# A change to a kernel

A Trainium2 kernel in raw Bass. Each change is traced through the code before it is run; then its result is given, and at the end why.

## The inputs

From the reference program:

~~~python
kernel_name = 'mk_gps_d4_gnn_r32_4ba3d9'
~~~

The reference program's inputs, by name, type and shape:

~~~text
x: float32 [3125, 256]
src: int32 [50000]
dst: int32 [50000]
edge_attr_128: float32 [50000, 128]
edge_type_2: int32 [50000]
L0_gnn_W1: float32 [256, 256]
L0_gnn_att_src1: float32 [4, 64]
L0_gnn_att_dst1: float32 [4, 64]
L0_gnn_b1: float32 [256]
L0_gnn_W2: float32 [256, 256]
L0_gnn_att_src2: float32 [4, 64]
L0_gnn_att_dst2: float32 [4, 64]
L0_gnn_b2: float32 [256]
L0_mix_Wq: float32 [256, 256]
L0_mix_bq: float32 [256]
L0_mix_Wk: float32 [256, 256]
L0_mix_bk: float32 [256]
L0_mix_Wv: float32 [256, 256]
L0_mix_bv: float32 [256]
L0_mix_Wfc: float32 [256, 256]
L0_mix_bfc: float32 [256]
L0_ffn_gate_w: float32 [256, 8]
L0_ffn_gate_b: float32 [8]
L0_ffn_W1: float32 [8, 256, 512]
L0_ffn_b1: float32 [8, 512]
L0_ffn_W2: float32 [8, 512, 256]
L0_ffn_b2: float32 [8, 256]
L1_gnn_W1: float32 [256, 256]
L1_gnn_W2: float32 [256, 256]
L1_mix_w_qkv: float32 [256, 768]
L1_mix_b_qkv: float32 [768]
L1_mix_kln_g: float32 [32]
L1_mix_kln_b: float32 [32]
L1_mix_vln_g: float32 [32]
L1_mix_vln_b: float32 [32]
L1_mix_w1: float32 [256, 256]
L1_mix_b1: float32 [256]
L1_mix_w2: float32 [256, 256]
L1_mix_b2: float32 [256]
L1_ffn_gate_w: float32 [256, 8]
L1_ffn_gate_b: float32 [8]
L1_ffn_w1: float32 [8, 256, 1024]
L1_ffn_b1: float32 [8, 1024]
L1_ffn_w2: float32 [8, 1024, 256]
L1_ffn_b2: float32 [8, 256]
L2_gnn_Wn: float32 [256, 256]
L2_gnn_bn: float32 [256]
L2_gnn_We: float32 [256, 128]
L2_gnn_be: float32 [256]
L2_gnn_attn: float32 [1, 1, 256]
L2_mix_W_qkv: float32 [256, 384]
L2_mix_W_out: float32 [128, 256]
L2_mix_b_out: float32 [256]
L2_ffn_gate_w: float32 [256, 16]
L2_ffn_gate_b: float32 [16]
L2_ffn_w1: float32 [16, 256, 512]
L2_ffn_b1: float32 [16, 512]
L2_ffn_w2: float32 [16, 512, 256]
L2_ffn_b2: float32 [16, 256]
L2_ffn_gamma: float32 [256]
L2_ffn_beta: float32 [256]
L3_gnn_Wk: float32 [2, 256, 256]
L3_gnn_Wq: float32 [2, 256, 256]
L3_gnn_Wv: float32 [2, 256, 256]
L3_gnn_Wa: float32 [2, 256, 256]
L3_gnn_Watt: float32 [2, 32, 2, 8, 8]
L3_gnn_Wmsg: float32 [2, 32, 2, 8, 8]
L3_gnn_pri: float32 [2, 32, 2]
L3_gnn_skip: float32 [2]
L3_mix_w_qkv: float32 [1536, 256]
L3_mix_w_out: float32 [256, 512]
L3_mix_b_out: float32 [256]
L3_ffn_router_w: float32 [8, 256]
L3_ffn_w1: float32 [8, 256, 256]
L3_ffn_b1: float32 [8, 256]
L3_ffn_w2: float32 [8, 256, 256]
L3_ffn_b2: float32 [8, 256]
~~~

## The kernel

This version passes the check below. Parts that the changes do not touch are left out, as marked.

~~~python
from contextlib import ExitStack
import concourse.bass as bass
from concourse import mybir
F32 = mybir.dt.float32
BF16 = mybir.dt.bfloat16
I32 = mybir.dt.int32
U32 = mybir.dt.uint32
ALU = mybir.AluOpType
ACT = mybir.ActivationFunctionType
AX = mybir.AxisListType
N, D, E = 3125, 256, 50000
P = 125
# ... lines 13 to 42 left out
    last = count // unroll * unroll
# ... lines 44 to 50 left out
        self.nc, self.ins, self.out = nc, ins, out
# ... lines 52 to 56 left out
        self.core, self.nc, self.name = core, core.nc, name
# ... lines 58 to 69 left out
    def sb(self, name, shape, dt=F32):
        return self.ctx.enter_context(self.nc.sbuf_tensor(f"{self.name}_{name}", shape, dt))
    def psum(self, name, shape, dt=F32):
        return self.ctx.enter_context(self.nc.psum_tensor(f"{self.name}_{name}", shape, dt))
    def sem(self, name):
        self.sems.append(self.nc.alloc_semaphore(f"{self.name}_{name}"))
        return self.sems[-1]
    def block(self):
        return self.ctx.enter_context(self.nc.Block())
def constants(core, keep):
    core.ident = keep.sb("ident", [128, 128])
    core.ones = keep.sb("ones", [128, 128])
    core.tri = keep.sb("tri", [128, 128])
    core.low = keep.sb("low", [128, 128])
    core.iota = keep.sb("iota", [128, 128])
    core.iotap = keep.sb("iotap", [128, 1])
    core.minusp = keep.sb("minusp", [128, 1])
    with Phase(core, "const") as ph:
        made = ph.sem("made")
        block = ph.block()
# ... lines 90 to 102 left out
def sort_edges(core, keep):
    ins = core.ins
    core.e_src = keep.sb("e_src", [128, TE], I32)
    core.e_srct = keep.sb("e_srct", [128, TE], I32)
    core.e_row = keep.sb("e_row", [128, TE])
    core.e_minusrow = keep.sb("e_minusrow", [128, TE])
    core.e_loc = keep.sb("e_loc", [128, TE])
    core.e_first = keep.sb("e_first", [128, TE])
    core.t_dst = keep.sb("t_dst", [104, 4])
    core.t_open = keep.sb("t_open", [104, 4])
    core.e_ee = keep.sb("e_ee", [128, TE])
    core.e_blk = keep.sb("e_blk", [1, TE], I32)
    core.locrow = core.dram("locrow", (TE * 128,))
    core.locrow16 = core.dram("locrow16", (TE * 128,), BF16)
    core.resets = core.dram("resets", (2, TE, 128))
    core.chain = core.dram("chain", (3, 2 * TE))
# ... lines 119 to 158 left out
            tmp = ph.sb("tmp", [128, EC])
# ... lines 160 to 193 left out
            def _(gp):
                gp.memset(pad[:, :, :], 0)
                gp.drain()
                gp.memset(pad[:, :, 1:2], -1).then_inc(padded, 1)
# ... lines 198 to 211 left out
            def _(act):
                for i in range(2):
                    act.wait_ge(turned, i + 1)
                    act.copy(rowsb[:, i, :, :], pt[:, :, :]).then_inc(rows_out, 1)
# ... lines 216 to 258 left out
            def _(sp):
                for g in range(2):
                    load_rows(sp, g, g)
                    load_attr(sp, g, g)
# ... lines 263 to 324 left out
            hot, delta, runs, looked, placed = ph.sem("hot"), ph.sem("delta"), ph.sem("runs"), ph.sem("looked"), ph.sem("placed")
# ... lines 326 to 329 left out
                def load(g, b):
                    if later(g):
                        sp.wait_ge(rows_used, g + 1)
                        sp.nop(nofuse=True)
                        sp.wait_ge(turned_hot, g - 1)
                        sp.nop(nofuse=True)
                        load_rows(sp, g, b)
                        sp.wait_ge(attr_used, g + 1)
                        load_attr(sp, g, b)
# ... lines 339 to 455 left out
    with Phase(core, "cols") as ph:
        R, J = 104, 4
# ... lines 458 to 478 left out
        block = ph.block()
# ... lines 480 to 582 left out
    _, blks = core.nc.values_load_multi_w_load_instructions(
        core.e_blk[0:1, bass.ds(first, n)], engines=[engine], min_val=0, max_val=NT - 1,
        skip_runtime_bounds_check_because="sort_edges counts the blocks up, from 0 to at most NT - 1")
    return blks
def edge_pass(core, name, kind, H, CT, acc, refs, crow, table, idx, look=None, early=None):
    nc = core.nc
    NCH, R, HT = TE // CT, CT * H, CT // 2
    NB = 8 if kind == "ee" else 4
    NM = 2 if kind == "hgt" else 4
    W = table.shape[1]
    F = D if kind == "hgt" else 0
    X = F + D
    WO = D + H + (H if kind == "gat" else 0)
    QT = 1 if kind == "ee" else CT // 4
    LT = BF16 if kind == "gat" else F32
# ... lines 598 to 604 left out
        top = ph.sb("top", [R, 2, 128])
# ... lines 606 to 612 left out
            hot = ph.sb("hot", [128, 2, CT * 128], LT)
# ... lines 614 to 624 left out
        s_mask = [ph.sem(f"mask{b}") for b in range(NM)]
        s_kept = [ph.sem(f"kept{b}") for b in range(4)]
        s_hot, s_found, s_prod, s_raw, s_rows, s_top, s_back, s_x, s_ex, s_msg, s_here, s_out, s_staged, s_added = (
            ph.sem(n) for n in ("hot", "found", "prod", "raw", "rows", "top", "back", "x", "ex", "msg", "here", "out", "staged", "added"))
        block = ph.block()
# ... lines 630 to 882 left out
def edge_join(core, name, H, CT, acc, refs, crow, tops):
    NCH, R, J = TE // CT, CT * H, 4
    WA = D + 2 * H
    WC = WA + (H + 1 if tops else 0)
# ... lines 887 to 892 left out
        part = ph.sb("part", [104, J, WC])
        at = ph.sb("at", [104, NT, J])
        hot = ph.sb("hot", [104, 2, J, P])
        off = ph.sb("off", [104, NT])
        keep = ph.sb("keep", [P, 2])
# ... lines 898 to 900 left out
        loaded, parts_in, sel, scaled, fac_ready, turned, hot_s, out_s, joined = (
            ph.sem(n) for n in ("loaded", "parts_in", "sel", "scaled", "fac_ready", "turned", "hot", "outs", "joined"))
        block = ph.block()
        @block.sync
        def _(sp):
            for i in range(3):
                sp.dma_start(rule[:, i, :], core.chain[i, :].partition_broadcast(H)).then_inc(loaded, 16)
            for j in range(J):
                sp.dma_start(part[:, j, 0:D + H], crow[104 * j:104 * j + 104, :]).then_inc(parts_in, 16)
# ... lines 910 to 928 left out
        def _(act):
            act.wait_ge(scaled, 1)
            act.activation(fac[:, 1:], fwd[:, :], ACT.Exp).then_inc(fac_ready, 1)
# ... lines 932 to 989 left out
def move(core, name, pairs):
    with Phase(core, name) as ph:
        moved = ph.sem("moved")
        block = ph.block()
        @block.sync
        def _(sp):
            with core.nc.allow_non_contiguous_dma(reason="short rows"):
                for dst, src in pairs:
                    sp.dma_start(dst, src).then_inc(moved, 16)
            sp.wait_ge(moved, 16 * len(pairs))
def on_vector(core, name, body):
    with Phase(core, name) as ph:
        block = ph.block()
        @block.vector
        def _(v):
            body(v)
            v.drain()
def on_scalar(core, name, body):
    with Phase(core, name) as ph:
        block = ph.block()
        @block.scalar
        def _(act):
            body(act)
            act.drain()
# ... lines 1014 to 1017 left out
def normalize(core, name, src, dst, G=1, gain=None):
    C = src.shape[2]
    W = C // G
    with Phase(core, name) as ph:
# ... lines 1022 to 1026 left out
        TQ = 5 if C <= 512 else 1
# ... lines 1028 to 1032 left out
        block = ph.block()
# ... lines 1034 to 1072 left out
        def _(act):
            for i in range(NT // TQ if G > 1 else 0):
                act.wait_ge(less, i + 1)
                if i >= 2:
                    act.wait_ge(taken, i - 1)
                act.activation(sq[:, i % 2, :, :], dst[:, i * TQ:(i + 1) * TQ, :], ACT.Square).then_inc(squared, 1)
            act.wait_ge(var, 1)
            act.activation(sd[:, :], ve[:, :], ACT.Sqrt).then_inc(root, 1)
def project(core, name, src, w, M, use, bias=None, table=None):
    mode, dst = use
    cuts = [(c, min(c + 512, M)) for c in range(0, M, 512)]
# ... lines 1084 to 1089 left out
            dst = ph.sb("passing", [P, 4, M])
        s_stored = [ph.sem(f"stored{b}") for b in range(4)]
        s_rows, s_turn, s_xt, s_mm, s_used = ph.sem("rows"), ph.sem("turned"), ph.sem("xt"), ph.sem("mm"), ph.sem("used")
        ptv = pt[:, :, 0:2 * P].rearrange("c b (k p) -> c b k p", k=2)
        block = ph.block()
# ... lines 1095 to 1113 left out
        def _(act):
            def lay(t, b):
                act.wait_ge(s_turn, t + 1)
                if later(t, 4):
                    act.wait_ge(s_mm, t - 3)
                act.copy(xt[:, b, :, :], ptv[:, b % 2, :, :]).then_inc(s_xt, 1)
            each(act, NT, lay, 4, peel=True)
# ... lines 1121 to 1166 left out
    pairs, c = [], 0
    for src in srcs:
# ... lines 1169 to 1175 left out
    pairs, c = [], 0
    for src in srcs:
# ... lines 1178 to 1185 left out
    arow = ph.sb("arow", [128, n * D])
    tmp = ph.sb("tmp", [128, 2, D])
# ... lines 1188 to 1202 left out
def gat(core, name, g, th, x=None, onward=None):
# ... lines 1204 to 1206 left out
        acc = ph.sb("acc", [P, NT, D + 2 * H])
# ... lines 1208 to 1211 left out
def gat_tail(core, name, H, acc, g, x, onward):
    a_s, a_d = g[:, :, D:D + H], g[:, :, D + H:D + 2 * H]
    den, top = acc[:, :, D:D + H], acc[:, :, D + H:D + 2 * H]
    HC, M = D // H, D + 2 * H
# ... lines 1216 to 1220 left out
        s_greatest, s_exp, s_factor, s_scaled, s_sum, s_e, s_y = (
            ph.sem(n) for n in ("greatest", "exp", "factor", "scaled", "sum", "e", "y"))
# ... lines 1223 to 1228 left out
        block = ph.block()
        if onward is not None:
            @block.sync
            def _(sp):
                for t in range(NT):
                    sp.wait_ge(s_take, t + 1)
                    sp.dma_start(table[P * t:P * t + PA, :], g[0:PA, t, 0:table.shape[1]]).then_inc(s_store, 16)
                    sp.dma_start(table[P * t + PA:P * t + P, :], g[PA:P, t, 0:table.shape[1]]).then_inc(s_store, 16)
                sp.wait_ge(s_store, 32 * NT)
# ... lines 1238 to 1327 left out
def gram(core, name, kv, K, left, right, out, sums=None):
    C = K // 128
# ... lines 1330 to 1332 left out
        acc = ph.psum("acc", [128, 512])
        ones = ph.psum("ones", [128, 512])
        s_st, s_mm, s_all = ph.sem("st"), ph.sem("mm"), ph.sem("all")
        block = ph.block()
# ... lines 1337 to 1361 left out
def normed_gram(core, name, src, w, K, W, g):
    C, G, Y = K // 128, 2 * K // W, 6
    cuts = [(c, c + 512) for c in range(0, 2 * K, 512)]
# ... lines 1365 to 1373 left out
        acc = ph.psum("acc", [128, 512])
        s_w, s_turn, s_xt, s_mm, s_y, s_sq, s_ve, s_sd, s_ln, s_gram = (
            ph.sem(n) for n in ("w", "turn", "xt", "mm", "y", "sq", "ve", "sd", "ln", "gram"))
        block = ph.block()
# ... lines 1378 to 1454 left out
def head_mask(core, name, mask, W, scale):
    B = 128 // W
# ... lines 1457 to 1460 left out
        block = ph.block()
        @block.gpsimd
        def _(gp):
            gp.memset(a[:, :], scale).then_inc(s, 1)
            gp.wait_ge(s, 1)
            gp.affine_select(out=b[:, :].rearrange("p (b w) -> p b w", b=B), in_=a[:, :].rearrange("p (b w) -> p b w", b=B),
                             compare_op=ALU.is_ge, fill=0.0, base=0, pattern=[[-W, B], [0, W]], channel_multiplier=1).then_inc(s, 1)
            gp.wait_ge(s, 2)
            gp.affine_select(out=mask[:, :].rearrange("p (b w) -> p b w", b=B), in_=b[:, :].rearrange("p (b w) -> p b w", b=B),
                             compare_op=ALU.is_ge, fill=0.0, base=W - 1, pattern=[[W, B], [0, W]], channel_multiplier=-1)
def chain(core, name, steps):
    with Phase(core, name) as ph:
        acc = ph.psum("acc", [128, 512])
        mm_s, out_s = ph.sem("mm"), ph.sem("out")
        block = ph.block()
        @block.tensor
        def _(pe):
            for i, (to, col, terms, add) in enumerate(steps):
                if i:
                    pe.wait_ge(out_s, i)
                o = acc[0:to.shape[0], 0:to.shape[1]]
                for j, (lhs, rhs) in enumerate(terms):
                    mm = pe.matmul(o, lhs, rhs, start=(j == 0), stop=(j == len(terms) - 1))
                mm.then_inc(mm_s, 1)
# ... lines 1485 to 1499 left out
        top = ph.sb("top", [P, W])
        one = ph.sb("one", [W, 1])
        wide = ph.sb("wide", [W, P])
# ... lines 1503 to 1506 left out
        block = ph.block()
        @block.tensor
        def _(pe):
            pe.wait_ge(s_v, 1)
            pe.transpose(pa[0:W, 0:P], top[:, :], core.ident[0:P, 0:P]).then_inc(s_p, 1)
            pe.wait_ge(s_v, 2)
            pe.transpose(pb[0:P, 0:W], wide[:, :], core.ident[0:W, 0:W]).then_inc(s_p, 1)
# ... lines 1514 to 1526 left out
def linear_mix(core, hold, name, src, K, W, scale, kv_w, q_t, out_w, kv_b=None, q_b=None, out_b=None, prepare=None, sums=False, normed=False):
    C = K // 128
    a, cvec = hold
    with Phase(core, f"{name}_kvs") as pk:
        g = pk.sb("g", [128, C, 128])
        m2 = pk.sb("m2", [128, C, D])
        mask = pk.sb("mask", [128, 128])
# ... lines 1534 to 1537 left out
        pairs = [(qt[:, :, :], q_t.rearrange("(c p) i -> p c i", p=128))]
# ... lines 1539 to 1576 left out
        on_vector(core, f"{name}_masked", masked)
        steps = []
        if out_w is not None:
            steps += [(m2[:, c, :], rsm[:, 0:1] if sums else None, [(g[:, c, :], wo[:, c, :])], None) for c in range(C)]
        steps += [(a[:, i, :], None, [(qt[:, c, 128 * i:128 * i + 128], m2[:, c, :]) for c in range(C)], None) for i in range(2)]
        if q_b is not None:
# ... lines 1583 to 1593 stand in the diff
    kept_xt = onward.get("xt") if wide else None
    passing = onward.get("passing", 0) if wide else 0
    of, s_of = xn if norm else x, None
    mixed = part["acc"] if part else xn
    B0, B1 = (1, 1) if part and wide else (2, 2)
    last_on_vector = onward.get("last") if wide else None
    gain = fetch.get("gain") if fetch else None
    finite = fetch.get("finite") if fetch else False
    TOP = fetch["TOP"] if fetch else 0
    NB = 8
    with Phase(core, name) as ph:
# ... lines 1605 to 1608 left out
        s_eps, s_load, s_x, s_var, s_sd, s_xn = (ph.sem(n) for n in ("eps", "load", "x", "var", "sd", "xn"))
        s_turn, s_xt, s_mm, s_take, s_out = (ph.sem(n) for n in ("turn", "xt", "mm", "take", "out"))
# ... lines 1611 to 1625 left out
        if fetch:
            y = ph.sb("y", [P, NB, TOP, D])
            s_in = [ph.sem(f"in{b}") for b in range(NB)]
# ... lines 1629 to 1638 left out
        if square is not None:
            p_square = ph.psum("p_square", [128, 2, 512])
            s_square = ph.sem("square")
        block = ph.block()
        def xt_of(t):
            return xt1[:, t, :, :] if kept_xt is not None else xt1[:, t % 2, :, :]
        @block.sync
        def _(sp):
# ... lines 1647 to 1652 stand in the diff
            for i in range(NT + 5):
                t = i
                if t < NT and part and back is not None:
                    if t >= 4:
                        sp.wait_ge(s_x, t - 3)
                    sp.dma_start(back[0:PA, t % 4, :], part["back"][P * t:P * t + PA, :]).then_inc(s_back[t % 4], 16)
                    sp.dma_start(back[PA:P, t % 4, :], part["back"][P * t + PA:P * t + P, :]).then_inc(s_back[t % 4], 16)
                if t < NT and out is not None:
                    sp.wait_ge(s_x, t + 1)
                    sp.dma_start(out[P * t:P * t + PA, :], x[0:PA, t, :]).then_inc(s_out, 16)
                    sp.dma_start(out[P * t + PA:P * t + P, :], x[PA:P, t, :]).then_inc(s_out, 16)
                if t < NT and keep is not None:
                    sp.wait_ge(s_xn, t + 1)
                    sp.dma_start(keep[0][P * t:P * t + PA, :], xn[0:PA, t, :]).then_inc(keep[1], 16)
                    sp.dma_start(keep[0][P * t + PA:P * t + P, :], xn[PA:P, t, :]).then_inc(keep[1], 16)
# ... lines 1668 to 1682 left out
            def _(gp):
                for t in range(NT):
                    if t >= NB:
                        gp.wait_ge(s_x, t - NB + 1)
                    for k in range(TOP):
                        gp.indirect_dma_start(y[:, t % NB, k, :], None, fetch["ty"],
                                              bass.IndirectOffsetOnAxis(ap=fetch["pos"][:, t, k:k + 1].bitcast(U32), axis=0)).then_inc(s_in[t % NB], 16)
        if mix or wide:
            @block.tensor
            def _(pe):
                for i in range(NT + 5):
# ... lines 1694 to 1711 left out
                    if wide and 0 <= t < NT:
# ... lines 1713 to 1718 left out
                        if square is not None:
                            for k in range(2):
                                pe.matmul(p_square[:, k, 0:D], of[:, t, 128 * k:128 * k + 128], of[:, t, :],
                                          start=t == 0, stop=t == NT - 1, skip_group_check=True)
                                mm = pe.matmul(p_square[:, k, D:D + 1], of[:, t, 128 * k:128 * k + 128], core.ones[0:P, 0:1],
# ... lines 1724 to 1726 left out
                    if wide and t >= 0:
                        if t == 0 and loads:
                            pe.wait_ge(s_load, 16 * len(loads))
# ... lines 1730 to 1736 stand in the diff
                                mm = pe.matmul(out1[:, t % B1, n, 0:d - c], xt_of(t)[:, k, :], w[:, k, c:d], start=k == 0, stop=k == 1)
                        mm.then_inc(s_mm, 1)
        @block.scalar
        def _(act):
            if norm:
                act.wait_ge(s_eps, 1)
            for i in range(NT + 6):
                t = i
                if mix and t < NT:
# ... lines 1746 to 1748 left out
                    act.copy(xt0[:, t % 2, :, :].rearrange("p k c -> p (k c)"), pt0[:, t % B0, 0:2 * P]).then_inc(s_xt0, 1)
                if gain is not None and t < NT:
                    act.wait_ge(s_var0, t + 1)
                    act.activation(sd[:, 0, t:t + 1], mv[:, 0, t, 1:2], ACT.Sqrt, bias=eps[:, 0:1]).then_inc(s_sd0, 1)
                t = i - 2
                if norm and 0 <= t < NT:
                    act.wait_ge(s_var, t + 1)
                    act.activation(sd[:, 1, t:t + 1], mv[:, 1, t, 1:2], ACT.Sqrt, bias=eps[:, 0:1]).then_inc(s_sd, 1)
                t = i - 3
                if norm and 0 <= t < NT:
                    act.wait_ge(s_shift, t + 1)
                    act.activation(xn[:, t, :], x[:, t, :], ACT.Identity, bias=mv[:, 1, t, 0:1], scale=sd[:, 1, t:t + 1]).then_inc(s_xn, 1)
                t = i - 4
                if wide and 0 <= t < NT:
                    act.wait_ge(s_turn, t + 1)
                    if t >= 2 and kept_xt is None:
                        act.wait_ge(s_mm, t - 1)
                    act.copy(xt_of(t).rearrange("p k c -> p (k c)"), pt1[:, t % 2, 0:2 * P]).then_inc(s_xt, 1)
                t = i - 6
                if passing > 512 and t >= 0:
                    act.wait_ge(s_mm, t + 1)
# ... lines 1770 to 1776 stand in the diff
        def _(v):
            v.memset(eps[:, :], 1e-5)
            if finite:
                for i, val in enumerate((0.0, 1e4, -1e4)):
                    v.memset(lims[:, i:i + 1], val)
            v.drain()
            v.sem_inc(s_eps, 1)
            def fetched(t):
                v.wait_ge(s_in[t % NB], 16 * TOP * (t // NB + 1))
                y0 = y[:, t % NB, 0, :]
                w0 = fetch["w8"][:, t, 0:1]
# ... lines 1788 to 1794 left out
                if TOP == 2:
                    to = y0 if gain is not None or fetch.get("plus") else x[:, t, :]
# ... lines 1797 to 1815 left out
            def scaled(t):
# ... lines 1817 to 1834 left out
            for i in range(NT + 6):
# ... lines 1836 to 1875 left out
                if wide and t >= 0:
                    v.wait_ge(s_mm, t + 1)
                    if t == 0 and loads:
                        v.wait_ge(s_load, 16 * len(loads))
# ... lines 1880 to 1890 stand in the diff
                            o = v.tensor_tensor(dst[:, t, c:d], out1[:, t % B1, n, 0:d - c], bias[:, c:d], ALU.add)
                        else:
                            o = v.tensor_copy(dst[:, t, c:d], out1[:, t % B1, n, 0:d - c])
                    if len(cuts) > 1 or passing:
                        v.drain()
# ... lines 1896 to 1901 stand in the diff
            if square is not None:
# ... lines 1903 to 1909 stand in the diff
    tx = core.dram(f"{name}_tx", (N, D))
    ty = core.dram(f"{name}_ty", (TT * 128, D))
    with Phase(core, name) as ph:
        s_tx = ph.sem("tx")
        w8 = ph.sb("w8", [P, NT, TOP])
        pos = ph.sb("pos", [P, NT, TOP], I32)
        te = ph.sb("te", [1, TT], I32)
        tok = ph.sb("tok", [128, TT], I32)
        with Phase(core, f"{name}_route") as pr:
# ... lines 1919 to 1924 left out
            before = pr.sb("before", [P, NE, NT + 1])
# ... lines 1926 to 1928 left out
            tmp = pr.sb("tmp", [P, NT, NE])
# ... lines 1930 to 2012 left out
                s_mm, s_io = pk.sem("mm"), pk.sem("io")
                block = pk.block()
                @block.gpsimd
                def _(gp):
                    gp.iota(io[:, :], [[1, TT]], 0, 0, allow_small_or_imprecise_dtypes=True)
                    gp.drain()
                    gp.sem_inc(s_io, 1)
                @block.tensor
                def _(pe):
                    pe.matmul(pa[:, 0:NT * NE], core.tri[0:P, 0:P], ohs[:, :, :].rearrange("p t e -> p (t e)"), start=True, stop=False)
                    pe.matmul(pa[:, 0:NT * NE].rearrange("p (t e) -> p t e", e=NE), core.ones[0:P, 0:P], before[:, :, 0:NT].rearrange("p e t -> p t e"), start=False, stop=True)
                    pe.matmul(pb[:, 0:NE], core.ones[0:P, 0:P], before[:, :, NT], start=True, stop=True).then_inc(s_mm, 1)
# ... lines 2025 to 2069 left out
            with Phase(core, f"{name}_invert") as pk:
                NQ, TQ = 5, NT // 5
                low = pk.sb("low", [P, NQ, TQ * TOP, 128], BF16)
                hot = pk.sb("hot", [P, NT * TOP, TT], BF16)
                high = pk.sb("high", [P, NQ, TQ * TOP, 2, TT], BF16)
                ids = pk.sb("ids", [P, NT, 1])
                part = pk.sb("part", [128, 2, TT])
# ... lines 2077 to 2089 stand in the diff
                        for i in range(TQ * TOP):
# ... lines 2091 to 2096 stand in the diff
                    v.tensor_tensor(hot[:, :, :], core.iota[0:P, 0:TT].unsqueeze(1).to_broadcast([P, NT * TOP, TT]),
                                    hi[:, :, :].rearrange("p t k -> p (t k)").unsqueeze(2).to_broadcast([P, NT * TOP, TT]), ALU.is_equal).then_inc(s_high, 1)
                    v.drain()
                    for q in range(NQ):
                        at = lo[:, q * TQ:(q + 1) * TQ, :].rearrange("p t k -> p (t k)")
                        v.tensor_tensor(low[:, q, :, :], core.iota[0:P, :].unsqueeze(1).to_broadcast([P, TQ * TOP, 128]),
# ... lines 2103 to 2107 left out
                        v.sem_inc(s_hot, 1)
                    v.wait_ge(s_mm, 1)
# ... lines 2110 to 2113 left out
        with Phase(core, f"{name}_experts") as pe_:
# ... lines 2115 to 2127 left out
            s_b2 = pe_.sem("b2")
# ... lines 2129 to 2133 left out
            def _(sp):
                def load(t, b):
                    if later(t, 4):
                        sp.wait_ge(s_down, t - 3)
                    e = sp.value_load(te[0:1, bass.ds(t, 1)], min_val=0, max_val=NE - 1)
                    sp.dma_start(w1b[:, b, :, :], w1[bass.ds(e, 1), :, :, :].rearrange("o p k f -> p (o k) f")).then_inc(s_w[b], 16)
                    sp.dma_start(w2b[:, b, :, :], w2[bass.ds(e, 1), :, :, :].rearrange("o p k f -> p (o k) f")).then_inc(s_w[b], 16)
                    sp.dma_start(b1b[:, b, :], b1[bass.ds(e, 1), :, :].rearrange("o p f -> p (o f)")).then_inc(s_w[b], 16)
                each(sp, TT, load, 4, peel=True)
# ... lines 2143 to 2145 left out
            def _(gp):
                def gather(t, b):
                    if later(t, 4):
                        gp.wait_ge(s_turn, t - 3)
                    gp.indirect_dma_start(xg[:, b, :], None, tx, bass.IndirectOffsetOnAxis(ap=tok[:, t:t + 1].bitcast(U32), axis=0)
                                          ).then_inc(s_x[b], 16)
                gp.wait_ge(s_tx, 32 * NT)
                for t in range(TT):
                    gather(t, t % 4)
# ... lines 2155 to 2219 left out
        mask = ph.sb("mask", [128, 128])
# ... lines 2221 to 2235 left out
        block = ph.block()
# ... lines 2237 to 2297 left out
    ins = core.ins
# ... lines 2299 to 2304 left out
            square = pm.sb("square", [128, 2, D + 1])
# ... lines 2306 to 2312 left out
                arow = pf.sb("arow", [128, 2, 2, D])
                tmp = pf.sb("tmp", [128, 2, 2, 2, D])
# ... lines 2315 to 2318 left out
                def _(pe):
                    pe.wait_ge(s_folded, 1)
                    for k in range(2):
                        mm = pe.matmul(p_cols[:, :], core.ones[:, 0:P], w[1][:, k, :], start=k == 0, stop=k == 1)
                    mm.then_inc(s_cols, 1)
# ... lines 2324 to 2359 left out
        after = core.dram("l0_gat2_th", (N, D + 4))
# ... lines 2361 to 2364 left out
    ins = core.ins
# ... lines 2366 to 2368 left out
    ins = core.ins
    o = {"xt": hold.sb("xt", [128, NT, 2, P]), "acc": hold.sb("acc", [P, NT, D]), "wkv": hold.sb("wkv", [128, 2, 512]),
         "bkv": hold.sb("bkv", [P, 512]), "gain": hold.sb("gain", [P, 2, 512]), "qt": hold.sb("qt", [128, 2, D]), "bq": hold.sb("bq", [128, 2]),
         "w1": hold.sb("w1", [128, 2, D]), "w2": hold.sb("w2", [128, 2, D]), "b1": hold.sb("b1", [128, 2]), "b2": hold.sb("b2", [1, D]),
         "mask": hold.sb("mask", [128, 128]), "table": core.dram("l1_table", (N, D))}
# ... lines 2374 to 2401 left out
    acc, table = o["acc"], o["table"]
# ... lines 2403 to 2431 left out
        def _(gp):
            for i in range(NG):
                if i >= RB:
                    gp.wait_ge(s_out, EG * (i - RB + 1))
                for j in range(EG):
                    gp.indirect_dma_start(g[:, i % RB, j, :], None, table,
                                          bass.IndirectOffsetOnAxis(ap=core.e_src[:, i * EG + j:i * EG + j + 1].bitcast(U32), axis=0)).then_inc(s_g[i % RB], 16)
# ... lines 2439 to 2595 left out
def layer1_ffn(core, settle, fetch):
    ins = core.ins
    moe(core, "f1_moe", settle, lambda f: fetch({"finite": True, **f}), 1, 8, 1024, ins["L1_ffn_gate_w"], ins["L1_ffn_gate_b"], ins["L1_ffn_w1"],
        ins["L1_ffn_b1"], ins["L1_ffn_w2"], ins["L1_ffn_b2"], ACT.Relu, "probs", capacity=-(-5 * N // 4 // 8) if (5 * N) % 32 == 0 else 5 * N // 32 + 1)
def open_layer2(core, hold):
    ins = core.ins
    o = {"acc": hold.sb("acc", [P, NT, D + 2]), "table": core.dram("l2_table", (N, D + 2))}
    w = hold.sb("w", [128, 2, 2 * D + 2])
    b = hold.sb("b", [P, D + 2])
# ... lines 2605 to 2615 stand in the diff
    W = 128
    a, cvec = hold
    top = ph.sb("mx_top", [P, W])
    one = ph.sb("mx_one", [W, 1])
    wide = ph.sb("mx_wide", [W, P])
# ... lines 2621 to 2623 left out
    mask = ph.sb("mx_mask", [128, W])
# ... lines 2625 to 2630 left out
    s_in, s_bias, s_half, s_mask = ph.sem("mx_in"), ph.sem("mx_bias"), ph.sem("mx_half"), ph.sem("mx_mask")
    s_top, s_turned, s_wide, s_back, s_less, s_exp = (ph.sem(f"mx_{n}") for n in ("top", "turned", "wide", "back", "less", "exp"))
# ... lines 2633 to 2637 left out
    def on_pool(gp):
        B = W // 32
        gp.memset(half[:, :], scale).then_inc(s_half, 1)
        gp.wait_ge(s_half, 1)
        gp.affine_select(out=gr[:, :].rearrange("p (b w) -> p b w", b=B), in_=half[:, :].rearrange("p (b w) -> p b w", b=B),
                         compare_op=ALU.is_ge, fill=0.0, base=0, pattern=[[-32, B], [0, 32]], channel_multiplier=1).then_inc(s_half, 1)
        gp.wait_ge(s_half, 2)
        gp.affine_select(out=mask[:, :].rearrange("p (b w) -> p b w", b=B), in_=gr[:, :].rearrange("p (b w) -> p b w", b=B),
                         compare_op=ALU.is_ge, fill=0.0, base=31, pattern=[[32, B], [0, 32]], channel_multiplier=-1).then_inc(s_mask, 1)
    def on_tensor(pe):
# ... lines 2648 to 2690 left out
def layer2(core, hold, x, xn, o):
# ... lines 2692 to 2695 left out
    with Phase(core, "l2_gnn") as ph:
# ... lines 2697 to 2701 left out
        def finish(v):
# ... lines 2703 to 2706 left out
            v.tensor_tensor(acc[:, :, 0:D], acc[:, :, 0:D], hs[:, :, :].to_broadcast([P, NT, D]), ALU.mult)
            v.drain()
# ... lines 2709 to 2794 stand in the diff
    H, CT = 32, 4
    table, crow = o["table"][l], core.dram(f"{name}_crow", (TE, D + H))
    with Phase(core, name) as ph:
# ... lines 2798 to 2802 left out
        part = {"acc": acc, "H": H, "den": best[:, :, :], "least": 1e-30, "old": xn if l == 0 else x, "rest": o["alpha"][0:P, l, 1:2],
                "back": o["kept"] if l == 1 else None}
        onward = {"w": o["w"][1], "M": 5 * D, "passing": 4 * D, "dst": o["q"], "table": o["table"][1], "loads": []} if l == 0 else None
# ... lines 2806 to 2817 left out
def build(nc, ins, out, layers=LAYERS, x_in=None):
    core = Core(nc, ins, out)
    last = len(layers)
    with Phase(core, "keep") as keep:
        x = keep.sb("x", [P, NT, D])
        xn = keep.sb("xn", [P, NT, D])
# ... lines 2824 to 2828 left out
            def _(sp):
                sp.dma_start(x[0:PA, :, :], nodes(ins["x"])[0:PA, :, :]).then_inc(s_first, 16)
                sp.dma_start(x[PA:P, :, :], nodes(ins["x"])[PA:P, :, :]).then_inc(s_first, 16)
        sort_edges(core, keep)
        hold = keep.sb("mix_a", [128, 2, D]), keep.sb("mix_c", [P, D])
        def settle(name, source):
            def body(**more):
                renew(core, name, x, xn, **source, **more)
            return body
        def fetch(name, done, opened=None):
            def body(f):
                if opened is not None:
                    renew(core, name, x, xn, fetch=f, onward=opened["onward"], out=opened.get("kept"))
                else:
                    renew(core, name, x, xn, fetch=f, norm=last > done, out=out if last == done else None)
            return body
# ... lines 2845 to 2850 left out
        source = layer0(core, hold, x, xn, s_first)
        if ends(1, source):
            return
        with Phase(core, "l1") as p1:
            o = open_layer1(core, p1) if last > 2 else None
            layer0_ffn(core, settle("f0_in", source), fetch("f0_out", 2, o))
            if last == 2:
                return
            layer1(core, x, xn, o)
        if ends(3, {}):
# ... lines 2861 to 2875 stand in the diff
        if ends(7, source):
            return
        layer3_ffn(core, settle("f3_in", source), fetch("f3_out", 8))
# ... lines 2879 to 2925 left out
~~~

## The check

Each version is built for the chip and then run in the instruction-level simulator with its race detector on. The run must end, and the outputs must be finite and agree with the reference within bounds. A version can fail by a data race, a semaphore race, a deadlock, NaN or inf, wrong values, a read of memory that it has not written, or a refusal by the build. The simulator fills memory that was never written with NaN and refuses most reads of bytes that still belong to an earlier tile.

## Change 1, to the kernel above

~~~diff
--- before.py
+++ after.py
@@ -1583,11 +1583,11 @@
             steps.append((cvec[:, :], None, [(bqs[:, c, :], m2[:, c, :]) for c in range(C)], bo[:, :] if out_b is not None else None))
         chain(core, f"{name}_chain", steps)
     return {"mix": (a, cvec if (q_b is not None or out_b is not None) else None)}
-def renew(core, name, x, xn, mix=None, part=None, fetch=None, norm=True, onward=None, keep=None, out=None, square=None):
+def renew(core, name, x, xn, mix=None, part=None, fetch=None, norm=True, onward=None, keep=None, out=None, square=None, beside=None):
     wide = onward is not None
     M = onward["M"] if wide else 0
-    beside = onward.get("beside", False) if wide else False
-    cuts = [(0, onward["passing"]), (onward["passing"], M)] if beside else [(c, min(c + 512, M)) for c in range(0, M, 512)]
+    twin = onward.get("beside", False) if wide else False
+    cuts = [(0, onward["passing"]), (onward["passing"], M)] if twin else [(c, min(c + 512, M)) for c in range(0, M, 512)]
     loads = onward["loads"] if wide else []
     bias = onward.get("bias") if wide else None
     table = onward.get("table") if wide else None
@@ -1647,6 +1647,8 @@
             with core.nc.allow_non_contiguous_dma(reason="short rows"):
                 for to, src in loads:
                     sp.dma_start(to, src).then_inc(s_load, 16)
+                if beside is not None:
+                    beside["load"](sp)
                 if gain is not None:
                     for to, src in fetch["gain_loads"]:
                         sp.dma_start(to, src).then_inc(s_gain, 16)
@@ -1730,7 +1732,7 @@
                         pe.wait_ge(s_xt, t + 1)
                         if t >= B1:
                             pe.wait_ge(s_take, t - B1 + 1)
-                            if passing > 512 or beside:
+                            if passing > 512 or twin:
                                 pe.wait_ge(s_half, t - B1 + 1)
                         for n, (c, d) in enumerate(cuts):
                             for k in range(2):
@@ -1770,7 +1772,7 @@
                     if t >= 4:
                         act.wait_ge(s_store[t % 4], 32 * (t // 4))
                     act.copy(rows[:, t % 4, 512:passing], out1[:, t % B1, 1, 0:passing - 512]).then_inc(s_half, 1)
-                if beside and t >= 0:
+                if twin and t >= 0:
                     act.wait_ge(s_mm, t + 1)
                     act.copy(dst[:, t, 0:M - passing], out1[:, t % B1, 1, 0:M - passing]).then_inc(s_half, 1)
         @block.vector
@@ -1880,11 +1882,11 @@
                     if passing:
                         if t >= 4:
                             v.wait_ge(s_store[t % 4], 32 * (t // 4))
-                        if beside:
+                        if twin:
                             v.tensor_tensor(rows[:, t % 4, :], out1[:, t % B1, 0, 0:passing], bias[:, 0:passing], ALU.add)
                         else:
                             v.tensor_copy(rows[:, t % 4, 0:min(passing, 512)], out1[:, t % B1, 0, 0:min(passing, 512)])
-                    if passing and not beside:
+                    if passing and not twin:
                         o = v.tensor_copy(dst[:, t, :], out1[:, t % B1, passing // 512, passing % 512:passing % 512 + M - passing])
                     for n, (c, d) in enumerate(cuts if not passing else []):
                         if bias is not None:
@@ -1896,6 +1898,9 @@
                         v.sem_inc(s_take, 1)
                     else:
                         o.then_inc(s_take, 1)
+            if beside is not None and "last" in beside:
+                beside["last"](v)
+                v.drain()
             if last_on_vector is not None:
                 last_on_vector(v)
                 v.drain()
@@ -1903,7 +1908,7 @@
                 v.wait_ge(s_square, NT)
                 v.tensor_copy(square[:, :, :], p_square[:, :, 0:D + 1])
                 v.drain()
-def moe(core, name, settle, fetch, TOP, NE, F, gate_w, gate_b, w1, b1, w2, b2, func, weigh, capacity=None):
+def moe(core, name, settle, fetch, TOP, NE, F, gate_w, gate_b, w1, b1, w2, b2, func, weigh, capacity=None, making=None):
     nc, ins = core.nc, core.ins
     TT = (TOP * N + 127 * NE) // 128
     FC = F // 128
@@ -2077,13 +2082,25 @@
                 p_tok = pk.psum("tok", [128, 512])
                 s_hot, s_mm, s_high, s_rowed = pk.sem("hot"), pk.sem("mm"), pk.sem("high"), pk.sem("rowed")
                 block = pk.block()
+                if making is not None:
+                    p_col = pk.psum("p_col", [128, 512])
+                    p_prod = pk.psum("p_prod", [128, 4, 512])
+                    @block.gpsimd
+                    def _(gp):
+                        making["pool"](gp)
                 @block.scalar
                 def _(act):
+                    if making is not None:
+                        making["act_first"](act, p_col)
                     act.wait_ge(s_high, 1)
                     for q in range(NQ):
                         act.activation(high[:, q, :, 1, :], hot[:, q * TQ * TOP:(q + 1) * TQ * TOP, :], ACT.Copy, scale=core.iotap[0:P, 0:1]).then_inc(s_rowed, 1)
+                    if making is not None:
+                        making["act_last"](act, p_prod)
                 @block.tensor
                 def _(pe):
+                    if making is not None:
+                        making["tensor_first"](pe, p_col)
                     for q in range(NQ):
                         pe.wait_ge(s_hot, q + 1)
                         pe.wait_ge(s_rowed, q + 1)
@@ -2091,6 +2108,8 @@
                             mm = pe.matmul(p_tok[:, 0:2 * TT], low[:, q, i, :], high[:, q, i, :, :].rearrange("p w s -> p (w s)"),
                                            start=q == 0 and i == 0, stop=q == NQ - 1 and i == TQ * TOP - 1)
                     mm.then_inc(s_mm, 1)
+                    if making is not None:
+                        making["tensor"](pe, p_prod)
                 @block.vector
                 def _(v):
                     v.tensor_copy(ids[:, :, 0], core.iota[0:P, 0:NT])
@@ -2605,11 +2624,25 @@
     def count_column(v):
         v.memset(w[:, :, D:D + 1], 0.0)
         v.memset(b[:, D:D + 1], 1.0)
-    on_vector(core, "l2_one", count_column)
-    move(core, "l2_w_in", [(w[:, :, 0:D], ins["L2_gnn_WnT"].rearrange("(k p) m -> p k m", p=128)),
-                           (w[:, :, D + 2:2 * D + 2], ins["L2_mix_kv"].rearrange("(k p) m -> p k m", p=128)),
-                           (b[:, 0:D], ins["L2_gnn_bn"].partition_broadcast(P))])
-    attended(core, hold, "l2_att", w, b, 1, D + 1, ins["L2_gnn_attn"].rearrange("a b c -> (a b c)"))
+    arow = hold.sb("arow", [128, D])
+    tmp = hold.sb("tmp", [128, 2, D])
+    s_in = hold.sem("w_in")
+    def load(sp):
+        sp.dma_start(w[:, :, 0:D], ins["L2_gnn_WnT"].rearrange("(k p) m -> p k m", p=128)).then_inc(s_in, 16)
+        sp.dma_start(w[:, :, D + 2:2 * D + 2], ins["L2_mix_kv"].rearrange("(k p) m -> p k m", p=128)).then_inc(s_in, 16)
+        sp.dma_start(b[:, 0:D], ins["L2_gnn_bn"].partition_broadcast(P)).then_inc(s_in, 16)
+        sp.dma_start(arow[:, :], ins["L2_gnn_attn"].rearrange("a b c -> (a b c)").partition_broadcast(128)).then_inc(s_in, 16)
+    def fold(v):
+        count_column(v)
+        v.wait_ge(s_in, 64)
+        v.tensor_tensor(tmp[:, :, :], w[:, :, 0:D], arow[:, :].unsqueeze(1).to_broadcast([128, 2, D]), ALU.mult)
+        v.drain()
+        v.tensor_reduce(w[:, :, D + 1:D + 2], tmp[:, :, :], AX.X, ALU.add)
+        v.drain()
+        v.tensor_tensor(tmp[0:P, 0, :], b[:, 0:D], arow[0:P, :], ALU.mult)
+        v.drain()
+        v.tensor_reduce(b[:, D + 1:D + 2], tmp[0:P, 0, :], AX.X, ALU.add)
+    o["fold"] = {"load": load, "last": fold}
     o["onward"] = {"w": w, "M": 2 * D + 2, "passing": D + 2, "beside": True, "bias": b, "dst": o["acc"], "table": o["table"], "loads": []}
     return o
 def soft_mix(core, ph, hold, kv, x, scale, q_t, out_w, out_b):
@@ -2709,86 +2742,98 @@
             v.scalar_tensor_tensor(out=x[:, :, :], in0=acc[:, :, 0:D], scalar=0.0, in1=x[:, :, :], op0=ALU.max, op1=ALU.add)
         on_vector(core, "l2_finish", finish)
     return {"mix": (hold[0], None)}
-def layer2_ffn(core, settle, fetch):
+def layer2_ffn(core, settle, fetch, making=None):
     ins = core.ins
     with Phase(core, "f2") as ph:
         gain = ph.sb("gain", [P, 2, D])
         gain_loads = [(gain[:, 0, :], ins["L2_ffn_gamma"].partition_broadcast(P)), (gain[:, 1, :], ins["L2_ffn_beta"].partition_broadcast(P))]
         moe(core, "f2_moe", settle, lambda f: fetch({"gain": gain, "gain_loads": gain_loads, **f}), 2, 16, 512, ins["L2_ffn_gate_w"], ins["L2_ffn_gate_b"],
-            ins["L2_ffn_w1"], ins["L2_ffn_b1"], ins["L2_ffn_w2"], ins["L2_ffn_b2"], ACT.Relu, "top logits")
-def open_layer3(core, hold):
+            ins["L2_ffn_w1"], ins["L2_ffn_b1"], ins["L2_ffn_w2"], ins["L2_ffn_b2"], ACT.Relu, "top logits", making=making)
+def open_layer3(core, hold, brief):
     ins = core.ins
-    o = {"w": [hold.sb(f"w{l}", [128, 2, 5 * D]) for l in range(2)], "wa": [hold.sb(f"wa{l}", [128, 2, D]) for l in range(2)],
+    o = {"w": [None, hold.sb("w1", [128, 2, 5 * D])], "wa": [hold.sb(f"wa{l}", [128, 2, D]) for l in range(2)],
          "alpha": hold.sb("alpha", [128, 2, 2]), "q": hold.sb("q", [P, NT, D]), "kept": core.dram("l3_x", (N, D)),
          "table": [core.dram(f"l3_tkm{l}", (N, 4 * D)) for l in range(2)]}
+    o["w"][0] = brief.sb("w0", [128, 2, 5 * D])
     w, wa, alpha = o["w"], o["wa"], o["alpha"]
-    with Phase(core, "l3_mats") as pm:
-        m8 = pm.sb("m8", [128, 2, 128])
-        tt = pm.sb("tt", [128, 2, 2, 2, 2, 8])
-        wt = pm.sb("wt", [128, 2, 2, 2, D])
-        pri = pm.sb("pri", [16, 2, 4])
-        pcol = pm.sb("pcol", [128, 8])
-        hot = pm.sb("hot", [16, 128])
-        bd = pm.sb("bd", [128, 2, 2, 2, 2, 128])
-        head_mask(core, "l3_m8a", m8[:, 0, :], 8, 8.0 ** -0.5)
-        head_mask(core, "l3_m8b", m8[:, 1, :], 8, 1.0)
-        move(core, "l3_in", [(alpha[:, l, 0:1], ins["L3_gnn_skip"][l:l + 1].partition_broadcast(128)) for l in range(2)]
+    m8 = brief.sb("m8", [128, 2, 128])
+    wide = brief.sb("wide", [128, 2, 2, 128])
+    tt = brief.sb("tt", [128, 2, 2, 2, 2, 8])
+    wt = brief.sb("wt", [128, 2, 2, 2, D])
+    pri = brief.sb("pri", [16, 2, 4])
+    pcol = brief.sb("pcol", [128, 8])
+    hot = brief.sb("hot", [16, 128])
+    bd = brief.sb("bd", [128, 2, 2, 2, 2, 128])
+    s_in, s_wide, s_edge, s_mask, s_hot, s_pcol, s_pcols, s_bd, s_scaled, s_mm, s_out = (
+        brief.sem(n) for n in ("in", "wide", "edge", "mask", "hot", "pcol", "pcols", "bd", "scaled", "mm", "out"))
+    pairs = ([(alpha[:, l, 0:1], ins["L3_gnn_skip"][l:l + 1].partition_broadcast(128)) for l in range(2)]
              + [(pri[:, l, 2 * c:2 * c + 2], ins["L3_gnn_pri"][l, 16 * c:16 * c + 16, :]) for l in range(2) for c in range(2)]
              + [(tt[:, l, i, t, c, :], ins[n][l, t, 128 * c:128 * c + 128, :]) for l in range(2) for i, n in enumerate(("L3_gnn_Watt", "L3_gnn_Wmsg"))
                 for t in range(2) for c in range(2)]
              + [(wt[:, l, i, :, :], ins[n][l].rearrange("(c p) i -> p c i", p=128)) for l in range(2) for i, n in enumerate(("L3_gnn_WkT", "L3_gnn_WvT"))]
              + [(w[l][:, :, 4 * D:5 * D], ins["L3_gnn_Wq"][l].rearrange("(k p) m -> p k m", p=128)) for l in range(2)]
              + [(wa[l][:, :, :], ins["L3_gnn_Wa"][l].rearrange("(k p) m -> p k m", p=128)) for l in range(2)])
-        with Phase(core, "l3_hot") as p2:
-            block = p2.block()
-            @block.gpsimd
-            def _(gp):
-                gp.affine_select(out=hot[:, :].rearrange("h (b w) -> h b w", w=8), in_=core.ones[0:16, :].rearrange("h (b w) -> h b w", w=8),
-                                 compare_op=ALU.is_equal, fill=0.0, base=0, pattern=[[-1, 16], [0, 8]], channel_multiplier=1)
-                gp.drain()
-        on_scalar(core, "l3_alpha", lambda act: act.activation(alpha[:, :, 0], alpha[:, :, 0], ACT.Sigmoid))
-        chain(core, "l3_pcol", [(pcol[:, :], None, [(hot[:, :], pri[:, :, :].rearrange("h l c -> h (l c)"))], None)])
-        with Phase(core, "l3_prod") as p3:
-            acc = p3.psum("acc", [128, 8, 512])
-            s_bd, s_mm = p3.sem("bd"), p3.sem("mm")
-            block = p3.block()
-            @block.vector
-            def _(v):
-                v.tensor_scalar(alpha[:, :, 1], alpha[:, :, 0], -1.0, 1.0, ALU.mult, ALU.add)
-                for l in range(2):
-                    for i in range(2):
-                        for t in range(2):
-                            for c in range(2):
-                                v.tensor_tensor(bd[:, l, i, t, c, :].rearrange("p (b f) -> p b f", f=8), m8[:, i, :].rearrange("p (b f) -> p b f", f=8),
-                                                tt[:, l, i, t, c, :].unsqueeze(1).to_broadcast([128, 16, 8]), ALU.mult)
-                v.drain()
-                for l in range(2):
-                    for t in range(2):
-                        for c in range(2):
-                            v.tensor_scalar(bd[:, l, 0, t, c, :], bd[:, l, 0, t, c, :], pcol[:, 4 * l + 2 * c + t:4 * l + 2 * c + t + 1], None, ALU.mult)
-                v.drain()
-                v.sem_inc(s_bd, 1)
-                for l in range(2):
-                    v.tensor_scalar(wa[l][:, :, :], wa[l][:, :, :], alpha[:, l, 0:1], None, ALU.mult)
-                for n in range(0, 8, 2):
-                    v.wait_ge(s_mm, n + 1)
-                    v.tensor_copy(w[n // 4][:, n // 2 % 2, 512 * (n % 2):512 * (n % 2) + 512], acc[:, n, :])
-                v.drain()
-            @block.tensor
-            def _(pe):
-                pe.wait_ge(s_bd, 1)
-                for n in range(8):
-                    l, r, t = n // 4, n // 2 % 2, n % 2
-                    for i in range(2):
-                        for c in range(2):
-                            mm = pe.matmul(acc[:, n, D * i + 128 * c:D * i + 128 * c + 128], wt[:, l, i, c, 128 * r:128 * r + 128], bd[:, l, i, t, c, :], start=True, stop=True)
-                    mm.then_inc(s_mm, 1)
-            @block.scalar
-            def _(act):
-                for n in range(1, 8, 2):
-                    act.wait_ge(s_mm, n + 1)
-                    act.copy(w[n // 4][:, n // 2 % 2, 512 * (n % 2):512 * (n % 2) + 512], acc[:, n, :])
-                act.drain()
+    def load(sp):
+        for to, src in pairs:
+            sp.dma_start(to, src).then_inc(s_in, 16)
+    def on_pool(gp):
+        gp.affine_select(out=hot[:, :].rearrange("h (b w) -> h b w", w=8), in_=core.ones[0:16, :].rearrange("h (b w) -> h b w", w=8),
+                         compare_op=ALU.is_equal, fill=0.0, base=0, pattern=[[-1, 16], [0, 8]], channel_multiplier=1).then_inc(s_hot, 1)
+        for i, scale in enumerate((8.0 ** -0.5, 1.0)):
+            gp.memset(wide[:, i, 0, :], scale).then_inc(s_wide, 1)
+        for i in range(2):
+            gp.wait_ge(s_wide, i + 1)
+            gp.affine_select(out=wide[:, i, 1, :].rearrange("p (b w) -> p b w", b=16), in_=wide[:, i, 0, :].rearrange("p (b w) -> p b w", b=16),
+                             compare_op=ALU.is_ge, fill=0.0, base=0, pattern=[[-8, 16], [0, 8]], channel_multiplier=1).then_inc(s_edge, 1)
+        for i in range(2):
+            gp.wait_ge(s_edge, i + 1)
+            gp.affine_select(out=m8[:, i, :].rearrange("p (b w) -> p b w", b=16), in_=wide[:, i, 1, :].rearrange("p (b w) -> p b w", b=16),
+                             compare_op=ALU.is_ge, fill=0.0, base=7, pattern=[[8, 16], [0, 8]], channel_multiplier=-1).then_inc(s_mask, 1)
+        gp.wait_ge(s_mask, 2)
+        gp.wait_ge(s_in, 16 * len(pairs))
+        for l in range(2):
+            for i in range(2):
+                for t in range(2):
+                    for c in range(2):
+                        gp.tensor_tensor(bd[:, l, i, t, c, :].rearrange("p (b f) -> p b f", f=8), m8[:, i, :].rearrange("p (b f) -> p b f", f=8),
+                                         tt[:, l, i, t, c, :].unsqueeze(1).to_broadcast([128, 16, 8]), ALU.mult).then_inc(s_bd, 1)
+    def on_tensor_first(pe, p_col):
+        pe.wait_ge(s_hot, 1)
+        pe.wait_ge(s_in, 16 * len(pairs))
+        pe.matmul(p_col[:, 0:8], hot[:, :], pri[:, :, :].rearrange("h l c -> h (l c)"), start=True, stop=True).then_inc(s_pcol, 1)
+    def on_tensor(pe, p_prod):
+        for n in range(8):
+            l, r, t = n // 4, n // 2 % 2, n % 2
+            if n % 4 == 0:
+                pe.wait_ge(s_scaled, 4 * (l + 1))
+                pe.wait_ge(s_bd, 8 * (l + 1))
+            if n >= 4:
+                pe.wait_ge(s_out, n - 3)
+            for i in range(2):
+                for c in range(2):
+                    mm = pe.matmul(p_prod[:, n % 4, D * i + 128 * c:D * i + 128 * c + 128], wt[:, l, i, c, 128 * r:128 * r + 128], bd[:, l, i, t, c, :],
+                                   start=True, stop=True)
+            mm.then_inc(s_mm, 1)
+    def on_act_first(act, p_col):
+        act.wait_ge(s_in, 16 * len(pairs))
+        act.activation(alpha[:, :, 0], alpha[:, :, 0], ACT.Sigmoid)
+        act.wait_ge(s_pcol, 1)
+        act.copy(pcol[:, :], p_col[:, 0:8])
+        act.drain()
+        act.activation(alpha[:, :, 1], alpha[:, :, 0], ACT.Identity, bias=core.ones[:, 0:1], scale=-1.0)
+    def on_act_last(act, p_prod):
+        for l in range(2):
+            act.activation(wa[l][:, :, :], wa[l][:, :, :], ACT.Copy, scale=alpha[:, l, 0:1])
+            act.wait_ge(s_bd, 8 * l + 4)
+            for t in range(2):
+                for c in range(2):
+                    at = 4 * l + 2 * c + t
+                    act.activation(bd[:, l, 0, t, c, :], bd[:, l, 0, t, c, :], ACT.Copy, scale=pcol[:, at:at + 1]).then_inc(s_scaled, 1)
+        for n in range(8):
+            act.wait_ge(s_mm, n + 1)
+            act.copy(w[n // 4][:, n // 2 % 2, 512 * (n % 2):512 * (n % 2) + 512], p_prod[:, n % 4, :]).then_inc(s_out, 1)
+        act.drain()
+    o["making"] = {"load": load, "pool": on_pool, "tensor_first": on_tensor_first, "tensor": on_tensor, "act_first": on_act_first, "act_last": on_act_last}
     o["onward"] = {"w": w[0], "M": 5 * D, "passing": 4 * D, "dst": o["q"], "table": o["table"][0], "loads": []}
     return o
 def hgt(core, name, l, x, xn, o):
@@ -2861,15 +2906,17 @@
             return
         with Phase(core, "l2") as p2:
             o = open_layer2(core, p2) if last > 4 else None
-            layer1_ffn(core, settle("f1_in", {}), fetch("f1_out", 4, o))
+            layer1_ffn(core, settle("f1_in", {"beside": o["fold"]} if o else {}), fetch("f1_out", 4, o))
             if last == 4:
                 return
             source = layer2(core, hold, x, xn, o)
         if ends(5, source):
             return
         with Phase(core, "l3") as p3:
-            o = open_layer3(core, p3) if last > 6 else None
-            layer2_ffn(core, settle("f2_in", source), fetch("f2_out", 6, o))
+            with Phase(core, "l3_brief") as p3b:
+                o = open_layer3(core, p3, p3b) if last > 6 else None
+                making = o["making"] if o else None
+                layer2_ffn(core, settle("f2_in", {**source, "beside": making} if making else source), fetch("f2_out", 6, o), making)
             if last == 6:
                 return
             source = layer3(core, hold, x, xn, o)
~~~

### Trace

1. Hunks in order.
 - `renew`: new parameter `beside`; the old local `beside` becomes `twin` in `cuts`, the tensor wait, the scalar copy and two vector branches. Sync calls `beside["load"](sp)`; vector calls `beside["last"](v)` and drains.
 - `moe`: new `making`. The invert phase gains PSUM `p_col` (1 bank) and `p_prod` (4 banks), a gpsimd body, and calls on scalar and tensor.
 - `open_layer2`: three setup calls become `load` and `fold`, with `arow`, `tmp` and `s_in`.
 - `open_layer3`: w0 and the temporaries move to `brief`, with eleven semaphores; the phases become functions on sync, pool, tensor and scalar.
 - `build`: passes `beside` and `making`, and opens `l3_brief`.

2. Rename. Is any use of the old flag left where `beside` is now a dict or None? Printed uses are `cuts`, `if passing > 512 or twin`, `if twin and t >= 0`, `if twin:` and `if passing and not twin`. All are converted. For layer 2, cuts are (0,258) and (258,514), as before.

3. Layer 2 load. `load` issues four DMAs on `s_in`, total 64, and `fold` waits 64, so no partial count is trusted. The memsets in `count_column` write w column 256 and b column 256; the DMAs write w 0:256 and 258:514, and b 0:256. These are disjoint.

4. `fold` hazards. tmp is written, drained, then reduced into w[:, :, 257:258] with shape [128,2,1]. A drain precedes the second write of tmp[0:P,0,:], another precedes the reduce into b[:, 257:258], and `renew` drains after it. Every column of w and b has a writer: 0:256 DMA, 256 memset, 257 reduce, 258:514 DMA for w. The reader is f1_out, a later phase. Its `"loads": []` needs no wait, because vector has passed 64 before f1_in's block ends. `arow` is loaded to 128 partitions, and the b product uses 0:P.

5. Call route. `settle("f1_in", {"beside": o["fold"]})` expands into `renew(..., **source, **more)`. Layer 2's returned source is {"mix": ...}, so adding "beside" collides with no key. `making` has no "last", and the test `"last" in beside` skips it.

6. Layer 3 loads. Pairs number 2+4+16+4+2+2 = 30, so `s_in` reaches 480. These DMAs start in f2_in and are consumed in f2's invert phase. Could they land on buffers reused meanwhile? The destinations belong to `l3` and `l3_brief`, both open around the whole moe. Pool, tensor and scalar each wait `16 * len(pairs)`, so 480 means all landed. The loads are inside the non-contiguous allowance.

7. Pool. `hot` comes from core.ones and increments `s_hot`. The two memsets raise `s_wide` to 1 and 2; the first select waits 1, the second 2. The next stage waits `s_edge` 1 and 2, then `s_mask` 2. For W=8, `head_mask` gives patterns [-8,16] and [8,16] and bases 0 and 7; these match. The Trainium skill (GPSIMD Engine Reference) warns that consecutive Pool instructions are no barrier between cores. Each dependent read here waits on the producer's semaphore, which meets that warning. All operands are SBUF.

8. bd handoff. Pool order is l, i, t, c, so l=0,i=0 gives counts 1..4, l=0,i=1 gives 5..8, l=1,i=0 gives 9..12, and the last is 16. Scalar waits `8 * l + 4`: 4, then 12. It rewrites only bd[:, l, 0, ...], exactly the finished part. Tensor waits `s_scaled` 4 and 8 and `s_bd` 8 and 16 before n=0 and n=4. No reader precedes a writer. Index `4 * l + 2 * c + t` is the old pcol index, so the visiting order changes nothing.

9. Scalar dependencies. Sigmoid writes alpha column 0 and the copy writes pcol. Then `act.drain()` stands before alpha column 1 is computed from column 0 as -1·a + 1. Later reads of alpha 0 and pcol as scales are also behind that drain. `wa` is scaled after the 480 wait. Is a per-partition scale legal with Copy? The `high` activation in the same block has that form, and the Trainium skill (ScalarE: Activation LUTs) describes [128,1] pointer scales.

10. PSUM. `p_col`, `p_prod` and `p_tok` take 1+4+1 = 6 of 8 banks in this phase; no outer PSUM allocation is printed. For n=0..3, tensor fills banks 0..3. n=4 waits `s_out` 1, set by copy 0 of bank 0; n=7 waits 4, set by copy 3. Copy n waits `s_mm` n+1. Could scalar read a bank under write? With copy 2 on bank 2, tensor can be at 3, 4 or 5, on banks 3, 0 and 1; n=6 needs `s_out` 3, which is copy 2 itself. No collision. The four matmuls of one n cover columns 0, 128, 256 and 384, each a complete group with start and stop. Clearing bits leaves the data, as the Trainium skill (PSUM) says.

11. Cycle check. Tensor first waits for pool and the DMAs. Scalar then waits for `s_pcol`, then `s_high` from vector. Vector produces `s_high` before its `s_hot` values and before waiting on its own `s_mm`. Tensor waits for local `s_hot` and `s_rowed`, finishes the token matmuls, then waits for `s_scaled`. Scalar reaches that after its five `s_rowed` increments. The closures' `s_mm` and `s_hot` are brief's and do not alias the block's. No cycle.

12. Lifetimes. w0 is in `brief`; its printed use is f2_out's onward matmul, inside `l3_brief`. `hgt` with l=0 takes `o["w"][1]`, which stays in p3, and wa, alpha and q stay too. Scalar copies fill columns 0:1024 of both weights and DMA fills 1024:1280. `act.drain()` ends the block before f2_out. The body of `layer3` is left out.

13. Space. Besides w0, brief adds m8 1024, wide 2048, tt 512, wt 8192, pri 32, pcol 32, hot 512 and bd 8192: 20544 bytes, now live through moe. The printed large items in f2_out are x and xn 51200, q 25600, w0 and w1 20480, wa 4096, y 16384, rows 16384 and gain 2048. With edge arrays near 13 KiB and small constants, the visible sum stays near 170 to 180 KB, below about 208 KiB. Hidden lines prevent an exact total. Brief's eleven semaphores join those of the inner phases; that sum cannot be formed either.

14. Weighing. Nothing printed fails. The riskiest new access is scalar's in-place scaling of bd while pool still writes its neighbours, closed by `act.wait_ge(s_bd, 8 * l + 4)`. Remaining doubt lies in unseen space and semaphore totals. The forecast is a pass.

Verdict before the run: it passes the check (chance of passing: 82 in 100).

### Result

The version passed the check. It also gave the right result on a Trainium2 chip.

## Why change 1 passed

A near version deadlocked:

~~~text
DeadlockException: Deadlock detected!
simulate(): machine quiescent with 27 timeline(s) still parked — deadlock:
  core 0 I-40050: parked on SemWait { wait: SyncWait { sync_type: semaphore, id: 119, ant_name: Some("l3_brief_pcol"), wait_mode: sem_ge_imm, wait_value: Some(1), wait_reg: None }, receive_overhead_ns: 8 }
  core 0 I-40092: parked on SemWait { wait: SyncWait { sync_type: semaphore, id: 144, ant_name: Some("f2_moe_invert_rowed"), wait_mode: sem_ge_imm, wait_value: Some(1), wait_reg: None }, receive_overhead_ns: 29 }
[cut]
~~~

From that version to this one:

~~~diff
--- before.py
+++ after.py
@@ -2100,4 +2100,6 @@
                 @block.tensor
                 def _(pe):
+                    if making is not None:
+                        making["tensor_first"](pe, p_col)
                     for q in range(NQ):
                         pe.wait_ge(s_hot, q + 1)
@@ -2108,5 +2110,5 @@
                     mm.then_inc(s_mm, 1)
                     if making is not None:
-                        making["tensor"](pe, p_col, p_prod)
+                        making["tensor"](pe, p_prod)
                 @block.vector
                 def _(v):
@@ -2796,8 +2798,9 @@
                         gp.tensor_tensor(bd[:, l, i, t, c, :].rearrange("p (b f) -> p b f", f=8), m8[:, i, :].rearrange("p (b f) -> p b f", f=8),
                                          tt[:, l, i, t, c, :].unsqueeze(1).to_broadcast([128, 16, 8]), ALU.mult).then_inc(s_bd, 1)
-    def on_tensor(pe, p_col, p_prod):
+    def on_tensor_first(pe, p_col):
         pe.wait_ge(s_hot, 1)
         pe.wait_ge(s_in, 16 * len(pairs))
         pe.matmul(p_col[:, 0:8], hot[:, :], pri[:, :, :].rearrange("h l c -> h (l c)"), start=True, stop=True).then_inc(s_pcol, 1)
+    def on_tensor(pe, p_prod):
         for n in range(8):
             l, r, t = n // 4, n // 2 % 2, n % 2
@@ -2831,5 +2834,5 @@
             act.copy(w[n // 4][:, n // 2 % 2, 512 * (n % 2):512 * (n % 2) + 512], p_prod[:, n % 4, :]).then_inc(s_out, 1)
         act.drain()
-    o["making"] = {"load": load, "pool": on_pool, "tensor": on_tensor, "act_first": on_act_first, "act_last": on_act_last}
+    o["making"] = {"load": load, "pool": on_pool, "tensor_first": on_tensor_first, "tensor": on_tensor, "act_first": on_act_first, "act_last": on_act_last}
     o["onward"] = {"w": w[0], "M": 5 * D, "passing": 4 * D, "dst": o["q"], "table": o["table"][0], "loads": []}
     return o
~~~

The weak place is the wait circle between scalar and tensor in the invert block. `on_act_first` holds scalar at `act.wait_ge(s_pcol, 1)` before its loop raises `s_rowed`, and tensor's token loop needs `pe.wait_ge(s_rowed, q + 1)`. The line that keeps this right is `making["tensor_first"](pe, p_col)`, ahead of that loop. The `p_col` matmul then needs only `s_hot` from pool and 480 from the 30 loads, and neither depends on scalar or on the token loop.

In the near version that matmul stood in `on_tensor`, after the loop. Scalar could not raise `s_rowed` before `s_pcol`, and tensor could not raise `s_pcol` before all five `s_rowed` values. The message counts 27 parked timelines, and its printed part shows these two waits, `l3_brief_pcol` at 1 and `f2_moe_invert_rowed` at 1. It does not name their engines, but the code gives them: scalar and tensor. The rule comes from the code: each engine takes its body in program order, so an increment placed behind a wait cannot serve whoever needs it before releasing that wait. The near version on a chip: not run.

The later handoffs hold too. `act.wait_ge(s_bd, 8 * l + 4)` admits only finished parts of `bd`, and `pe.wait_ge(s_out, n - 3)` guards the reuse of each `p_prod` bank.

The trace in hindsight. The forecast was right. Step 11 decided it: it put the tensor-first matmul before scalar's `s_pcol` wait and found no cycle, the very point where the near version parked. Steps 8 and 10 closed the shared `bd` and the bank reuse. The recount agrees: 30 loads and 480, 16 products, 8 scalings, 6 banks in the invert block, 20544 bytes in brief besides w0.

Step 13 estimated the space and left the semaphore total open because of left-out lines; step 10 took no outer PSUM from what is printed; step 12 left the body of `layer3` open. The pass settles that space, banks and semaphores suffice and that no later reader broke.

To carry over. When setup work is threaded into a block whose engines already wait on each other, list each engine's waits and increments in body order, and check that every new increment stands ahead of any wait that its receiver releases only after waiting for that increment.
